# A change to a kernel

A Trainium2 kernel in raw Bass. Each change is traced through the code before it is run; then its result is given, and at the end why.

## The inputs

From the reference program:

~~~python
kernel_name = 'mk_metaformer_d2_conv_nhwc512_r4_d45907'
~~~

The reference program's inputs, by name, type and shape:

~~~text
x: float32 [8, 24, 24, 128]
L0_conv_wq_w: float32 [16, 128]
L0_conv_wq_b: float32 [16]
L0_conv_wk_w: float32 [16, 128]
L0_conv_wk_b: float32 [16]
L0_conv_wv_w: float32 [16, 128]
L0_conv_wv_b: float32 [16]
L0_conv_out_w: float32 [128, 16]
L0_conv_out_b: float32 [128]
L0_conv_w_bias_table: float32 [24, 24]
L0_ffn_router: float32 [128, 8]
L0_ffn_shared_gate: float32 [128, 64]
L0_ffn_shared_up: float32 [128, 64]
L0_ffn_shared_down: float32 [64, 128]
L0_ffn_W_gate: float32 [8, 128, 64]
L0_ffn_W_up: float32 [8, 128, 64]
L0_ffn_W_down: float32 [8, 64, 128]
L1_conv_Wq: float32 [128, 16]
L1_conv_Wk: float32 [128, 16]
L1_conv_Wv: float32 [128, 128]
L1_conv_gamma: float32 [1]
L1_ffn_switch_w: float32 [16, 128]
L1_ffn_switch_b: float32 [16]
L1_ffn_expert_w: float32 [16, 128, 128]
L1_ffn_expert_b: float32 [16, 128]
~~~

## The kernel

This version passes the check below. Parts that the changes do not touch are left out, as marked.

~~~python
from contextlib import ExitStack
import concourse.bass as bass
from concourse import mybir
F32 = mybir.dt.float32
F32R = mybir.dt.float32r
BF16 = mybir.dt.bfloat16
I32 = mybir.dt.int32
ALU = mybir.AluOpType
ACT = mybir.ActivationFunctionType
AX = mybir.AxisListType
B, S, C = 8, 24, 128
SS = S * S
N = B * SS
P = 128
NT = N // P
HID = 16
G96 = 4 * S
T96 = SS // G96
E2, H2 = 8, 64
NB2 = E2 // 2 + 1
E1 = 16
CAP = int(1.2 * N / E1)
SR = P
SLOTS = E1 * 3 * SR
GT = 9
CH = 3 * P
HALF = SS // 2
NB_SS = -(-SS // P)
EPS_C, EPS_T = 1e-6, 1e-5
K_ID, K_TRI, K_ONE, K_DIAG, K_SEL, K_SGN, K_PRI, K_EB = 0, 128, 256, 384, 480, 992, 994, 1026
K_N = K_EB + 16
K_COLS = K_N + NT
class Steps:
    def __init__(self, eng, sem):
        self.eng, self.sem, self.base, self.n = eng, sem, 0, 0
    def did(self, ins):
        ins.then_inc(self.sem, 1)
        self.n += 1
    def wait(self):
        self.eng.wait_ge(self.sem, self.base + self.n)
# ... lines 41 to 46 left out
def metaformer_kernel(nc, A, out):
    ctx = ExitStack()
    with ctx:
        def sb(name, shape, dt=F32):
            return ctx.enter_context(nc.sbuf_tensor(name, shape, dt))
        early, early_sems = ExitStack(), []
        def sem(name):
            early_sems.append(early.enter_context(nc.semaphore(name)))
            return early_sems[-1]
        def sems(name, n=2):
            return [sem(f"{name}{j}") for j in range(n)]
        def late_sem(name):
            return ctx.enter_context(nc.semaphore(name))
        def late_sems(name, n=2):
            return [late_sem(f"{name}{j}") for j in range(n)]
        R = sb("R", [P, NT, C])
        konst = sb("konst", [P, K_COLS])
        ident = konst[:, K_ID:K_ID + P]
        xn = [sb(f"xn{p}", [P, GT, C]) for p in range(2)]
        NG = NT // GT
        st_all = sb("st", [P, NG, GT, 6])
        sm_all = sb("sm", [P, NG, 6, GT])
        rstd_all = sb("rstd", [P, NG, GT])
        st, sm, rstd = ([a[:, g] for g in range(NG)] for a in (st_all, sm_all, rstd_all))
        xTf = [sb(f"xTf{p}", [P, CH]) for p in range(2)]
        wide0 = sb("wide0", [P, 2 * NB_SS * NB_SS * P])
        wide1 = sb("wide1", [P, N], F32R)
        wide2 = sb("wide2", [P, N], F32R)
        neg_half = sb("neg_half", [P, GT])
        psum = [ctx.enter_context(nc.psum_tensor(f"ps{j}", [P, 1024], F32)) for j in range(4)]
        bank = [psum[j // 2][:, (j % 2) * 512:(j % 2) * 512 + 512] for j in range(8)]
        slots = nc.dram_tensor("slots", [2 * SLOTS + N, C], F32, kind="Internal").ap()
# ... lines 79 to 82 left out
        def norm_moments(d, ins, n, p, rows, eps, var_ok, mean=0.5):
# ... lines 84 to 98 left out
        NORM_STEPS = 7
# ... lines 100 to 115 left out
        wd = sb("wd", [P, NB2, C])
        sel = sb("sel", [P, E2 // 2 * P], F32R)
# ... lines 118 to 124 left out
        W_QK, W_V = wcol, wcol + C
        ld = sem("ld")
        ld2 = sem("ld2")
        local = ExitStack()
        ctx.callback(local.close)
        def lsb(name, shape, dt=F32):
            return local.enter_context(nc.sbuf_tensor(name, shape, dt))
# ... lines 132 to 134 left out
        xall = stage1.enter_context(nc.sbuf_tensor("xall", [G96, B * T96, C], F32))
        NB1 = B * T96
        st1 = stage1.enter_context(nc.sbuf_tensor("st1", [G96, NB1, 6], F32))
        sm1 = stage1.enter_context(nc.sbuf_tensor("sm1", [G96, 4, NB1], F32))
        rstd1 = stage1.enter_context(nc.sbuf_tensor("rstd1", [G96, NB1], F32))
        half1 = stage1.enter_context(nc.sbuf_tensor("half1", [G96, 2 * T96], F32))
        scaled = [stage1.enter_context(nc.sbuf_tensor(f"scaled{j}", [G96, T96 * 3 * HID], F32)) for j in range(2)]
        centre = stage1.enter_context(nc.sbuf_tensor("centre", [P, P], F32))
        wc = stage1.enter_context(nc.sbuf_tensor("wc", [C, 3 * HID], F32))
        xaT = [wide0[:, p * SS:(p + 1) * SS] for p in range(2)]
        KB = (4, 5, 6)
        xa_in = sems("xa_in", B)
        xaT_ps, xaT_ok, var_ok, rstd_ok, kvq_ps, scl_ok, kvq_ok, wc_ps, wc_ok, cen = (
            sem(n) for n in "xaT_ps xaT_ok var_ok rstd_ok kvq_ps scl_ok kvq_ok wc_ps wc_ok cen".split())
        dve1, msk = sem("dve1"), sem("msk")
        wo0 = sem("wo0")
        ldi, ldw, ldb = sem("ldi"), sem("ldw"), sem("ldb")
        LOADS2 = 9
        ldt, ldk, ldo, ldr, lds = (sem(n) for n in "ldt ldk ldo ldr lds".split())
        with nc.Block() as block:
            @block.sync
            def _(sp):
                for b in range(B):
                    sp.dma_start(xall[:, T96 * b:T96 * (b + 1), :],
                                 A["x"][b].rearrange("(t r) w c -> (r w) t c", r=4)).then_inc(xa_in[b], 16)
                    if b == 0:
                        sp.dma_start(ident, A["konst"][:, K_ID:K_ID + P]).then_inc(ldi, 16)
                        sp.dma_start(wkvq[:], A["wkvq"]).then_inc(ldw, 16)
                    if b == 2:
                        sp.dma_start(bkvq[:], A["bkvq"].to_broadcast([G96, T96 * 3 * HID])).then_inc(ldb, 16)
                for k in range(4):
                    sp.dma_start(tabT[k * S:(k + 1) * S, :], A["tabT"]).then_inc(ldt, 16)
                sp.dma_start(konst[:, K_ID + P:], A["konst"][:, K_ID + P:]).then_inc(ldk, 16)
                sp.wait_ge(wo0, 1)
                sp.dma_start(wo[0:HID, :], A["woT"]).then_inc(ldo, 16)
                sp.dma_start(wo[32:33, :], A["ob"].rearrange("(o c) -> o c", o=1)).then_inc(ldo, 16)
                sp.dma_start(R[:], A["x"].rearrange("b h w c -> (b h w) c").rearrange(
                    "(t p) c -> p t c", p=P)).then_inc(ldr, 16)
                sp.dma_start(wstage[:], A["wstage"]).then_inc(lds, 16)
            @block.gpsimd
            def _(pool):
                nc.gpsimd.memset(wo[:], 0.0).then_inc(wo0, 1)
                nc.gpsimd.memset(neg_half[:], -0.5).then_inc(msk, 1)
                nc.gpsimd.memset(half1[:], -0.5).then_inc(msk, 1)
                nc.gpsimd.memset(wide0[0:33, 2 * SS:N], 1.0).then_inc(msk, 1)
                pool.wait_ge(msk, 3)
                def add_bias(b):
                    pool.wait_ge(scl_ok, b + 1)
                    nc.gpsimd.tensor_tensor(kvq[:, b], scaled[b % 2][:].rearrange("p (t d) -> p t d", t=T96),
                                            bkvq[:].rearrange("p (t d) -> p t d", t=T96), ALU.add).then_inc(kvq_ok, 1)
                for i in range(B // 2):
                    at = slice(2 * T96 * i, 2 * T96 * (i + 1))
                    pool.wait_ge(var_ok, i + 1)
                    nc.gpsimd.tensor_tensor(rstd1[:, at], sm1[:, 3, at], half1[:], ALU.pow).then_inc(rstd_ok, 1)
                    if i == 0:
                        pool.wait_ge(ldb, 16)
                    else:
                        add_bias(2 * i - 2)
                        add_bias(2 * i - 1)
                add_bias(B - 2)
                add_bias(B - 1)
            @block.vector
            def _(dve):
                d = Steps(dve, dve1)
                def variances(i):
                    for b in (2 * i, 2 * i + 1):
                        dve.wait_ge(xa_in[b], 16)
                        for t in range(T96 * b, T96 * (b + 1)):
                            ins = nc.vector.bn_stats(st1[:, t, :], xall[:, t, :])
                    d.did(ins)
                    d.wait()
                    at = slice(2 * T96 * i, 2 * T96 * (i + 1))
                    d.did(nc.vector.tensor_tensor(sm1[:, 0, at], st1[:, at, 1], st1[:, at, 4], ALU.subtract))
                    d.did(nc.vector.tensor_tensor(sm1[:, 1, at], st1[:, at, 2], st1[:, at, 5], ALU.add))
                    d.wait()
                    d.did(nc.vector.tensor_tensor(sm1[:, 2, at], sm1[:, 0, at], sm1[:, 0, at], ALU.mult))
                    d.wait()
                    d.did(nc.vector.scalar_tensor_tensor(sm1[:, 2, at], sm1[:, 2, at], C / 4.0, sm1[:, 1, at],
                                                         ALU.mult, ALU.add))
                    d.wait()
                    nc.vector.tensor_scalar(sm1[:, 3, at], sm1[:, 2, at], 1.0 / C, EPS_C,
                                            ALU.mult, ALU.add).then_inc(var_ok, 1)
                def scale(b):
                    dve.wait_ge(rstd_ok, b // 2 + 1)
                    dve.wait_ge(kvq_ps, b + 1)
                    if b >= 2:
                        dve.wait_ge(kvq_ok, b - 1)
                    nc.vector.tensor_tensor(scaled[b % 2][:].rearrange("p (t d) -> p t d", t=T96),
                                            bank[KB[b % 3]][:G96, :T96 * 3 * HID].rearrange("p (t d) -> p t d", t=T96),
                                            rstd1[:, T96 * b:T96 * (b + 1)].unsqueeze(2).to_broadcast([G96, T96, 3 * HID]),
                                            ALU.mult).then_inc(scl_ok, 1)
                dve.wait_ge(ldi, 16)
                nc.vector.tensor_scalar(centre[:], ident, -1.0 / C, None, ALU.add).then_inc(cen, 1)
                variances(0)
                variances(1)
                scale(0)
                scale(1)
                variances(2)
                scale(2)
                scale(3)
                variances(3)
                for b in range(4, B):
                    scale(b)
            @block.tensor
            def _(pe):
                def transposes1(b):
                    p = b % 2
                    pe.wait_ge(xa_in[b], 16)
                    if b >= 2:
                        pe.wait_ge(xaT_ok, b - 1)
                    for t in range(T96):
                        last = nc.tensor.transpose(
                            psum[p][:, (t // 3) * 512 + (t % 3) * G96:(t // 3) * 512 + (t % 3) * G96 + G96],
                            xall[:, T96 * b + t, :], ident[:G96, :G96])
                    last.then_inc(xaT_ps, 1)
                def project(b):
                    pe.wait_ge(xaT_ok, b + 1)
                    if b >= 3:
                        pe.wait_ge(scl_ok, b - 2)
                    o = bank[KB[b % 3]]
                    for t in range(T96):
                        last = nc.tensor.matmul(o[:G96, t * 3 * HID:(t + 1) * 3 * HID],
                                                xaT[b % 2][:, t * G96:(t + 1) * G96], wc[:],
                                                start=True, stop=True)
                    last.then_inc(kvq_ps, 1)
                pe.wait_ge(ldi, 16)
                transposes1(0)
                pe.wait_ge(ldw, 16)
                pe.wait_ge(cen, 1)
                nc.tensor.matmul(bank[7][:, :3 * HID], centre[:], wkvq[:], start=True, stop=True).then_inc(wc_ps, 1)
                transposes1(1)
                pe.wait_ge(wc_ok, 1)
                for b in range(B):
                    project(b)
                    if b + 2 < B:
                        transposes1(b + 2)
            @block.scalar
            def _(act):
                def copy1(b):
                    act.wait_ge(xaT_ps, b + 1)
                    if b >= 2:
                        act.wait_ge(kvq_ps, b - 1)
                    nc.scalar.activation(xaT[b % 2].rearrange("c (h n) -> c h n", h=2),
                                         psum[b % 2][:].rearrange("c (h n) -> c h n", h=2)[:, :, :HALF],
                                         ACT.Copy).then_inc(xaT_ok, 1)
                copy1(0)
                act.wait_ge(wc_ps, 1)
                nc.scalar.activation(wc[:], bank[7][:, :3 * HID], ACT.Copy).then_inc(wc_ok, 1)
                for b in range(1, B):
                    copy1(b)
        stage1.close()
        TD = T96 * HID
# ... lines 287 to 294 left out
        mix_ps, qTs, y_ok, tok_ps, tok_ok, ones2 = (sem(n) for n in "mix_ps qTs y_ok tok_ps tok_ok ones2".split())
        y_in = sems("y_in")
        TOK = (6, 7, 0, 1)
# ... lines 298 to 300 left out
        def btd(a):
            return a[:].rearrange("p b (t d) -> p b t d", t=T96)
        def half(a, h):
            return a[:, 4 * h:4 * h + 4].rearrange("p b (t d) -> p b t d", t=T96)
        var3, rs3, dve3, nm3 = (sem(n) for n in "var3 rs3 dve3 nm3".split())
        xn3 = sems("xn3")
        nmr3 = [lsb(f"nmr3_{g}", [P, GT]) for g in range(2)]
        with nc.Block() as block:
            @block.vector
            def _(dve):
                d = Steps(dve, dve2)
                f = Steps(dve, dve3)
                def stats3(n):
                    dve.wait_ge(tok_ok, n + 1)
                    for t in range(3 * n, 3 * n + 3):
                        ins = nc.vector.bn_stats(st[t // GT][:, t % GT, :], R[:, t, :])
                    if n % 3 == 2:
                        norm_moments(f, ins, GT, n // 3, P, EPS_T, var3, mean=-0.5 if n < 6 else 0.5)
                d.did(nc.vector.tensor_reduce(kx[:], kv4[:, :, :, 0, :].rearrange("p b t d -> p t d b"), AX.X, ALU.max))
                d.wait()
                for h in range(2):
                    nc.vector.tensor_tensor(half(ek, h), kv4[:, 4 * h:4 * h + 4, :, 0, :],
                                            kx[:].unsqueeze(1).to_broadcast([G96, 4, T96, HID]),
                                            ALU.subtract).then_inc(ksub, 1)
                dve.wait_ge(eqs, 1)
                d.did(nc.vector.tensor_scalar(eq[:], eq[:], 1.0, None, ALU.add))
                dve.wait_ge(tab, 1)
                dve.wait_ge(ldk, 16)
                nc.vector.tensor_tensor(Wmix[:].rearrange("p (k i) -> p k i", k=4),
                                        konst[:G96, K_DIAG:K_DIAG + G96].rearrange("p (k i) -> p k i", k=4),
                                        tabT[:].unsqueeze(1).to_broadcast([G96, 4, S]), ALU.mult).then_inc(wmix, 1)
                for h in range(2):
                    dve.wait_ge(eks, h + 1)
                    nc.vector.tensor_tensor(half(ekv, h), half(ek, h), kv4[:, 4 * h:4 * h + 4, :, 1, :],
                                            ALU.mult).then_inc(ekvs, 1)
                for h in range(2):
                    m = mt[:, 2 * h:2 * h + 2]
                    dve.wait_ge(qTs, h + 1)
                    d.did(nc.vector.tensor_tensor(m[:, 1], bank[3 * h][:TD, :CH], m[:, 0], ALU.mult))
                    d.wait()
                    d.did(nc.vector.reciprocal(m[:, 0], m[:, 1]))
                    d.wait()
                    nc.vector.tensor_tensor(y[h][:], bank[3 * h + 1][:TD, :CH], m[:, 0], ALU.mult).then_inc(y_ok, 1)
                dve.wait_ge(split_h, 1)
                dve.wait_ge(ldr, 16)
                nc.vector.tensor_tensor(gu_w[1][:], wstage[:], gu_w[0][:].bitcast(F32), ALU.subtract)
                for i in range(2):
                    for j in range(NT // 6):
                        n = NT // 6 * i + j
                        dve.wait_ge(tok_ps, n + 1)
                        nc.vector.tensor_tensor(R[:, 3 * n:3 * n + 3, :], R[:, 3 * n:3 * n + 3, :],
                                                bank[TOK[n % len(TOK)]][:, :CH].rearrange("p (t c) -> p t c", c=C),
                                                ALU.add).then_inc(tok_ok, 1)
                        if n:
                            stats3(n - 1)
                stats3(NT // 3 - 1)
            @block.scalar
            def _(act):
                act.wait_ge(ldt, 64)
                nc.scalar.activation(tabT[:], tabT[:], ACT.Exp).then_inc(tab, 1)
                nc.scalar.activation(btd(eq), kv4[:, :, :, 2, :], ACT.Exp, scale=-1.0).then_inc(eqs, 1)
                for h in range(2):
                    act.wait_ge(ksub, h + 1)
                    nc.scalar.activation(ek[:, 4 * h:4 * h + 4], ek[:, 4 * h:4 * h + 4], ACT.Exp).then_inc(eks, 1)
                for h in range(2):
                    act.wait_ge(mix_ps, h + 1)
                    nc.scalar.activation(mt[:, 2 * h], bank[3 * h + 2][:TD, :CH], ACT.Copy).then_inc(qTs, 1)
                act.wait_ge(ones2, 1)
                for h in range(2):
                    act.wait_ge(y_ok, h + 1)
                    for t in range(1, T96, 2):
                        to = ytok[0:HID, :].rearrange("d (b t n) -> d b t n", b=B, t=T96)
                        act.dma_start(to[:, 4 * h:4 * h + 4, t, :],
                                      y[h][t * HID:(t + 1) * HID, :].rearrange("d (b n) -> d b n", b=4)
                                      ).then_inc(y_in[h], 16)
                    if h == 0:
                        act.wait_ge(lds, 16)
                        nc.scalar.activation(gu_w[0][:], wstage[:], ACT.Copy).then_inc(split_h, 1)
                for g in range(2):
                    act.wait_ge(nm3, g + 1)
                    for t in range(GT):
                        ins = nc.scalar.activation(xn[g][:, t, :], R[:, GT * g + t, :], ACT.Identity,
                                                   bias=nmr3[g][:, t:t + 1], scale=rstd[g][:, t:t + 1])
                        if t % 3 == 2:
                            ins.then_inc(xn3[g], 1)
            @block.gpsimd
            def _(pool):
                nc.gpsimd.memset(ytok[:, :2 * SS], 1.0).then_inc(ones2, 1)
                for g in range(NG):
                    pool.wait_ge(var3, g + 1)
                    norm_rstd(GT, g, P, rs3)
                    if g < 2:
                        pool.wait_ge(rs3, g + 1)
                        nc.gpsimd.tensor_tensor(nmr3[g][:], sm[g][:, 4, :], rstd[g][:], ALU.mult).then_inc(nm3, 1)
            @block.sync
            def _(sp):
                sp.dma_start(wd[:, 0:NB2 - 1, :], A["wd"].rearrange("(k p) c -> p k c", p=P)).then_inc(ld2, 16)
                sp.dma_start(wd[0:H2, NB2 - 1, :], A["wd_s"]).then_inc(ld2, 16)
                sp.dma_start(rt2[:], A["rt2"]).then_inc(ld2, 16)
                sp.wait_ge(ones2, 1)
                for h in range(2):
                    sp.wait_ge(y_ok, h + 1)
                    for t in range(0, T96, 2):
                        to = ytok[0:HID, :].rearrange("d (b t n) -> d b t n", b=B, t=T96)
                        sp.dma_start(to[:, 4 * h:4 * h + 4, t, :],
                                     y[h][t * HID:(t + 1) * HID, :].rearrange("d (b n) -> d b n", b=4)
                                     ).then_inc(y_in[h], 16)
                sp.dma_start(rt1[:], A["rt1"]).then_inc(ld2, 16)
                sp.dma_start(rb1[:], A["rb1"].rearrange("(o e) -> o e", o=1).to_broadcast([P, E1])).then_inc(ld2, 16)
                sp.dma_start(gam[:], A["gam"].rearrange("(o e) -> o e", o=1).to_broadcast([P, 1])).then_inc(ld2, 16)
                sp.dma_start(ew[:], A["ew"]).then_inc(ld2, 16)
                sp.dma_start(eb[:], A["eb"].rearrange("(o e) c -> o e c", o=1).to_broadcast([P, E1, C])).then_inc(ld2, 16)
                sp.dma_start(ebr[:], A["eb"]).then_inc(ld2, 16)
                sp.wait_ge(ld2, 16 * LOADS2)
            @block.tensor
            def _(pe):
                pe.wait_ge(wmix, 1)
                pe.wait_ge(dve2, 2)
                for h in range(2):
                    pe.wait_ge(ekvs, h + 1)
                    for b in range(4):
                        at = slice(b * G96, (b + 1) * G96)
                        nc.tensor.matmul(bank[3 * h][:TD, at], ek[:, 4 * h + b], Wmix[:], start=True, stop=True)
                        nc.tensor.matmul(bank[3 * h + 1][:TD, at], ekv[:, 4 * h + b], Wmix[:], start=True, stop=True)
                        last = nc.tensor.transpose(bank[3 * h + 2][:TD, at], eq[:, 4 * h + b], ident[:G96, :G96])
                    last.then_inc(mix_ps, 1)
                pe.wait_ge(ldo, 32)
                for h in range(2):
                    pe.wait_ge(y_in[h], 16 * T96)
                    for j in range(NT // 6):
                        n = NT // 6 * h + j
                        if n >= len(TOK):
                            pe.wait_ge(tok_ok, n - len(TOK) + 1)
                        for t in range(3):
                            last = nc.tensor.matmul(bank[TOK[n % len(TOK)]][:, t * P:(t + 1) * P],
                                                    ytok[:, (3 * n + t) * P:(3 * n + t + 1) * P], wo[:],
                                                    start=True, stop=True)
                        last.then_inc(tok_ps, 1)
        local.close()
        TRIPS3 = NG // 2
        BEFORE = 2
        var5, rs5, xn5, dve5, k0 = (late_sem(n) for n in "var5 rs5 xn5 dve5 k0".split())
        V = [sb(f"V{p}", [P, NB_SS, C + 1]) for p in range(2)]
        Q = [sb(f"Q{p}", [97, NB_SS * P], F32R) for p in range(3)]
        K = [sb(f"K{p}", [97, NB_SS * P], F32R) for p in range(3)]
        carry = sb("carry", [P, 2, E1])
        lg2 = sb("lg2", [P, NT, E2])
        mx = [sb(f"mx{p}", [P, NB_SS - 1 + P]) for p in range(2)]
        pt_tiles = [wide0[:, p * NB_SS * NB_SS * P:(p + 1) * NB_SS * NB_SS * P].rearrange("j (k i) -> j k i", k=NB_SS)
                    for p in range(2)]
        nomax = sb("nomax", [33, SS])
        local = ExitStack()
        ctx.callback(local.close)
        xTH, xTL = wide1, wide2
        lm3, lg3 = sems("lm3"), sems("lg3")
        tr3, xt3, xl3 = (sem(n) for n in "tr3 xt3 xl3".split())
        dve3b, ex3, spl3, cps3, cH3, cL3, cz3, sl3, wz3 = (
            sem(n) for n in "dve3b ex3 spl3 cps3 cH3 cL3 cz3 sl3 wz3".split())
        cT = lsb("cT", [P, N], F32R)
        CB = [0, 1, 4, 5, 6, 7]
        TB = 4
        TH = NT // 2
        EARLY = TH // TB
        d8, ex8 = ([a[:, h * TH:(h + 1) * TH] for h in range(2)] for a in (
            lsb("d8", [P, NT, E2]), lsb("ex8", [P, NT, E2])))
        weights = lsb("weights", [P, NT, E2])
        w8 = [lsb(f"w8_{k}", [P, TH, E2]) for k in range(3)]
        col = [lsb(f"col{k}", [P, TH]) for k in range(2)]
        TOP2_STEPS = 15
        def wide(c):
            return c[:].unsqueeze(2).to_broadcast([P, TH, E2])
        def first_max(d, v, oh, tmp, m):
            pri = konst[:, K_PRI:K_PRI + E2].unsqueeze(1).to_broadcast([P, TH, E2])
            d.did(nc.vector.tensor_tensor(tmp[:], v, wide(m), ALU.is_equal))
            d.wait()
            d.did(nc.vector.tensor_tensor(tmp[:], tmp[:], pri, ALU.mult))
            d.wait()
            d.did(nc.vector.tensor_reduce(m[:], tmp[:], AX.X, ALU.max))
            d.wait()
            d.did(nc.vector.tensor_tensor(oh[:], tmp[:], wide(m), ALU.is_equal))
            d.wait()
        def choose(d, h):
            lg = lg2[:, h * TH:(h + 1) * TH, :]
            d.did(nc.vector.tensor_reduce(col[0][:], lg, AX.X, ALU.max))
            d.wait()
            nc.vector.tensor_tensor(d8[h], lg, wide(col[0]), ALU.subtract).then_inc(sl3, 1)
            first_max(d, lg, w8[0], w8[2], col[0])
            d.eng.wait_ge(sl3, h + 1)
            d.did(nc.vector.scalar_tensor_tensor(lg, w8[0][:], -1.0e30, d8[h], ALU.mult, ALU.add))
            d.wait()
            d.did(nc.vector.tensor_reduce(col[1][:], lg, AX.X, ALU.max))
            d.wait()
            first_max(d, lg, w8[1], w8[2], col[1])
            d.did(nc.vector.tensor_tensor(w8[0][:], w8[0][:], w8[1][:], ALU.add))
        def weigh(d, h):
            d.eng.wait_ge(ex3, h + 1)
            d.did(nc.vector.tensor_reduce(col[0][:], ex8[h], AX.X, ALU.add))
            d.wait()
            d.did(nc.vector.reciprocal(col[1][:], col[0][:]))
            d.did(nc.vector.tensor_tensor(w8[1][:], w8[0][:], ex8[h], ALU.mult))
            d.wait()
            nc.vector.tensor_tensor(weights[:, h * TH:(h + 1) * TH], w8[1][:], wide(col[1]),
                                    ALU.mult).then_inc(spl3, 1)
        with nc.Block() as block:
            @block.gpsimd
            def _(pool):
                nc.gpsimd.memset(wd[H2:P, NB2 - 1, :], 0.0).then_inc(wz3, 1)
                pool.wait_ge(wz3, 1)
                nc.gpsimd.memset(cT[:].bitcast(F32), 0.0).then_inc(cz3, 1)
            @block.vector
            def _(dve):
                def apply(g):
                    dve.wait_ge(rs3, g + 1)
                    dve.wait_ge(tr3, 3 * (g - 1))
                    for t in range(GT):
                        ins = nc.vector.tensor_scalar(xn[g % 2][:, t, :], R[:, GT * g + t, :], sm[g][:, 4, t:t + 1],
                                                      rstd[g][:, t:t + 1], ALU.subtract, ALU.mult)
                        if t % 3 == 2:
                            ins.then_inc(xn3[g % 2], 1)
                def low_halves3(g):
                    for u in range(3 * g, 3 * g + 3):
                        dve.wait_ge(xt3, u + 1)
                        at = slice(CH * u, CH * (u + 1))
                        nc.vector.tensor_tensor(xTL[:, at], bank[CB[u % 6]][:, :CH], xTH[:, at].bitcast(F32),
                                                ALU.subtract).then_inc(xl3, 1)
                def keep_logits(g):
                    u = 3 * g + 2
                    dve.wait_ge(lm3[u % 2], u // 2 + 1)
                    nc.vector.tensor_copy(lg2[:, GT * g:GT * (g + 1), :],
                                          bank[2 + g % 2][:, :GT * E2].rearrange("p (t e) -> p t e", e=E2)
                                          ).then_inc(lg3[g % 2], 1)
                low_halves3(0)
                apply(2)
                low_halves3(1)
                keep_logits(0)
                apply(3)
                keep_logits(1)
                dve.wait_ge(lg3[1], 1)
                d = Steps(dve, dve3b)
                choose(d, 0)
                for g in range(2, NG):
                    low_halves3(g)
                    keep_logits(g)
                weigh(d, 0)
                assert d.n == TOP2_STEPS, d.n
            @block.scalar
            def _(act):
                for i in range(TRIPS3):
                    for u in range(6):
                        q, n = u % 2, 3 * i + u // 2
                        act.wait_ge(tr3, 6 * i + u + 1)
                        if n:
                            act.wait_ge(lm3[q], n)
                        nc.scalar.activation(xTf[q][:], bank[CB[u]][:, :CH], ACT.Copy)
                        nc.scalar.activation(xTH[:, slice(CH * (6 * i + u), CH * (6 * i + u + 1))], bank[CB[u]][:, :CH],
                                             ACT.Copy).then_inc(xt3, 1)
                act.wait_ge(sl3, 1)
                nc.scalar.activation(ex8[0], d8[0], ACT.Exp).then_inc(ex3, 1)
                nc.scalar.activation(sel[:], konst[:, K_SEL:K_SEL + E2 * H2], ACT.Copy)
            @block.tensor
            def _(pe):
                def logits(i, u):
                    q = u % 2
                    pe.wait_ge(xt3, 6 * i + u + 1)
                    if u % 3 == 0 and i:
                        pe.wait_ge(lg3[u // 3], i)
                    for t in range(3):
                        k = 3 * (u % 3) + t
                        last = nc.tensor.matmul(bank[2 + u // 3][:, k * E2:(k + 1) * E2], xTf[q][:, t * P:(t + 1) * P],
                                                rt2[:], start=True, stop=True)
                    last.then_inc(lm3[q], 1)
                for i in range(TRIPS3):
                    for u in range(6):
                        pe.wait_ge(xn3[u // 3], 3 * i + u % 3 + 1)
                        if i:
                            pe.wait_ge(xl3, u + 1)
                        for t in range(3):
                            last = nc.tensor.transpose(bank[CB[u]][:, t * P:(t + 1) * P],
                                                       xn[u // 3][:, 3 * (u % 3) + t, :], ident)
                        last.then_inc(tr3, 1)
                        if u:
                            logits(i, u - 1)
                    logits(i, 5)
        with nc.Block() as block:
            @block.vector
            def _(dve):
                d = Steps(dve, dve3b)
                d.n = TOP2_STEPS
                choose(d, 1)
                weigh(d, 1)
                for b in range(NT // TB):
                    dve.wait_ge(cH3, b + 1)
                    at = slice(b * TB * P, (b + 1) * TB * P)
                    nc.vector.tensor_tensor(cT[32:32 + E2, at], bank[b % 8][:E2, :], cT[0:E2, at].bitcast(F32),
                                            ALU.subtract).then_inc(cL3, 1)
            @block.scalar
            def _(act):
                def high_weights(first, end):
                    for b in range(first, end):
                        act.wait_ge(cps3, b + 1)
                        nc.scalar.activation(cT[0:E2, b * TB * P:(b + 1) * TB * P], bank[b % 8][:E2, :],
                                             ACT.Copy).then_inc(cH3, 1)
                act.wait_ge(cz3, 1)
                high_weights(0, EARLY)
                act.wait_ge(sl3, 2)
                nc.scalar.activation(ex8[1], d8[1], ACT.Exp).then_inc(ex3, 1)
                high_weights(EARLY, NT // TB)
            @block.tensor
            def _(pe):
                for b in range(NT // TB):
                    if b == EARLY:
                        pe.wait_ge(spl3, 2)
                    if b >= 8:
                        pe.wait_ge(cL3, b - 7)
                    for t in range(TB):
                        last = nc.tensor.transpose(bank[b % 8][:E2, t * P:(t + 1) * P], weights[:, b * TB + t, :], ident)
                    last.then_inc(cps3, 1)
        s4 = [lsb(f"s4_{q}", [P, CH]) for q in range(2)]
        t4 = [lsb(f"t4_{q}", [P, CH]) for q in range(2)]
# ... lines 620 to 625 left out
        ZFILLS = SLOTS // (SR * 12) + NT // 12
        TRIPS = N // CH // 2
        UB = 2 * NB2
        UPT = 2 * (NB2 - 1)
        UPS = NB2 - 1
# ... lines 631 to 636 left out
            def _(pool):
                nc.gpsimd.memset(zrow[:], 0.0).then_inc(z4, 1)
                z = Steps(pool, k0)
                firsts = [(K[q][:], 0.0) for q in range(3)] + [(Q[q][64:97, :], 0.0) for q in range(3)]
                firsts += [(Q[q][r:r + 1, :], -1.0) for q in range(3) for r in (64, 96)]
                firsts += [(Q[q][:, SS:], 0.0) for q in range(3)]
                firsts += [(V[p][64:P, NB_SS - 1, :C], 0.0) for p in range(2)]
                firsts += [(V[p][:, :, C:C + 1], 1.0) for p in range(2)] + [(carry[:], 0.0)]
                firsts += [(mx[p][:], 0.0) for p in range(2)] + [(nomax[:], 0.0)]
                firsts += [(pt_tiles[p][64:P, NB_SS - 1, :], 0.0) for p in range(2)]
                firsts += [(pt_tiles[0][:, :, SS:], 0.0), (pt_tiles[1][:, :, :P - SS % P], 0.0)]
                for ap, value in firsts:
                    z.did(nc.gpsimd.memset(ap.bitcast(F32), value))
                    z.wait()
                for g in range(BEFORE):
                    pool.wait_ge(var5, g + 1)
                    norm_rstd(GT, g, P, rs5)
            @block.sync
            def _(sp):
                sp.wait_ge(z4, 1)
                for k in range(SLOTS // (SR * 12)):
                    sp.dma_start(slots[k * SR * 12:(k + 1) * SR * 12, :].rearrange("(p t) c -> p t c", t=12),
                                 zrow[:SR]).then_inc(zf4, 16)
                for k in range(NT // 12):
                    first = SLOTS + k * P * 12
                    sp.dma_start(slots[first:first + P * 12, :].rearrange("(p t) c -> p t c", t=12),
                                 zrow[:]).then_inc(zf4, 16)
                sp.wait_ge(zf4, 16 * ZFILLS)
# ... lines 665 to 725 left out
            def _(act):
                def silu(i, u):
                    q, n = use(i, u)
                    r = rows(u % NB2)
                    act.wait_ge(g_ps[q], n + 1)
                    act.wait_ge(h_ok[q], n)
                    nc.scalar.activation(s4[q][:r], bank[q][:r, :CH], ACT.Silu).then_inc(s_ok[q], 1)
                def trip(i, final):
                    for u in range(UB):
                        if u + 1 < UB:
                            silu(i, u + 1)
                        elif not final:
                            silu(i + 1, 0)
                        if u % NB2 == NB2 - 1:
                            p = u // NB2
                            q, n = use(i, u)
                            act.wait_ge(dn[q], n + 1)
                            act.wait_ge(zt[p], i)
                            nc.scalar.activation(y4[p][:], bank[5 + p][:, :CH], ACT.Copy).then_inc(yS[p], 1)
                silu(0, 0)
                trip(0, False)
                with act.Fori(1, TRIPS - 1) as i:
                    trip(i, False)
                trip(TRIPS - 1, True)
# ... lines 750 to 805 left out
        GN = GT * P
        JB = [(k * P, min(P, SS - k * P)) for k in range(NB_SS)]
        PT = pt_tiles
        PT_AT = [0, P - SS % P]
        hT, lT = wide1, wide2
        SPLIT = 3
        LAST = B + 5
        gidx = sb("gidx", [P, NT], I32)
        prob = sb("prob", [P, NT])
        local = ExitStack()
# ... lines 816 to 822 left out
        oh = [lsb(f"oh{p}", [P, GT, E1], BF16) for p in range(2)]
        lg = [lsb(f"lg{p}", [P, GT, E1]) for p in range(2)]
# ... lines 825 to 838 left out
        NBANK = 4
        ROUTED = NG - 1
        DENSE = tuple(range(GT * ROUTED, NT))
        NXE, NYE = 9, 6
# ... lines 843 to 854 left out
        NPART = NT // 3
# ... lines 856 to 931 left out
            def _(sp):
                for done in early_sems:
                    sp.sem_clear(done)
                for n in range(B):
                    q = n % 3
                    sp.wait_ge(st_ok, n + 1)
                    if n >= 3:
                        sp.wait_ge(et_ps, NB_SS * (n - 2))
                    sp.dma_start(Q[q][0:64, :SS].bitcast(F32), sQK[n % 2][0:64, :].bitcast(F32)).then_inc(qk_in[n % 2], 16)
                    sp.dma_start(K[q][0:64, :SS].bitcast(F32), sQK[n % 2][64:128, :].bitcast(F32)).then_inc(
                        qk_in[n % 2], 16)
                    if n >= 3:
                        sp.dma_start(K[q][64:97, :SS].bitcast(F32), nomax[:]).then_inc(no_max, 16)
                sp.wait_ge(sc6[0], 16 * GT * 2)
                sp.wait_ge(sc6[1], 16 * GT)
                for e in range(E1):
                    if e >= NXE:
                        sp.wait_ge(tr7, e - NXE + 1)
                    sp.dma_start(xe[e % NXE][:], rows_in[e]).then_inc(in7[e], 16)
                for part in range(ROUTED * 3):
                    at = slice(3 * part, 3 * part + 3)
                    sp.wait_ge(r8, part + 1)
                    sp.dma_start(out_t[:, at, :], R[:, at, :]).then_inc(o8, 16)
                for c in range(3):
                    at = slice(GT * ROUTED + 3 * c, GT * ROUTED + 3 * c + 3)
                    sp.wait_ge(d8o, c + 1)
                    sp.dma_start(out_t[:, at, :], R[:, at, :]).then_inc(o8, 16)
                sp.wait_ge(o8, 16 * NPART)
# ... lines 960 to 1351 left out
                def logits(g, c):
                    pe.wait_ge(l_xt, 3 * g + c + 1)
                    for t in range(3):
                        last = nc.tensor.matmul(l_bank(g, c)[:, CH + t * E1:CH + (t + 1) * E1],
                                                router_in(g, c)[:, t * P:(t + 1) * P], rt1[:], start=True, stop=True)
                    last.then_inc(l_ps, 1)
# ... lines 1358 to 1470 left out
def lay_out(inputs):
# ... lines 1472 to 1475 left out
    qk = [np.tile(g["L1_conv_Wq"], (1, 4)), np.tile(g["L1_conv_Wk"], (1, 4))]
    return {
# ... lines 1478 to 1480 left out
        "bkvq": np.tile(np.concatenate([g[f"L0_conv_w{n}_b"] for n in "kvq"]), T96)[None],
# ... lines 1482 to 1494 left out
def kernel(**inputs):
# ... lines 1496 to 1500 left out
    A = {n[3:]: nc.dram_tensor(n, a.shape, mybir.dt.from_np(a.dtype), kind="ExternalInput").ap()
         for n, a in arrays.items()}
    out = nc.dram_tensor("out", (B, S, S, C), F32, kind="ExternalOutput").ap()
# ... lines 1504 to 1507 left out
~~~

## The check

Each version is built for the chip and then run in the instruction-level simulator with its race detector on. The run must end, and the outputs must be finite and agree with the reference within bounds. A version can fail by a data race, a semaphore race, a deadlock, NaN or inf, wrong values, a read of memory that it has not written, or a refusal by the build. The simulator fills memory that was never written with NaN and refuses most reads of bytes that still belong to an earlier tile.

## Change 1, to the kernel above

~~~diff
--- before.py
+++ after.py
@@ -147,7 +147,7 @@
         xaT_ps, xaT_ok, var_ok, rstd_ok, kvq_ps, scl_ok, kvq_ok, wc_ps, wc_ok, cen = (
             sem(n) for n in "xaT_ps xaT_ok var_ok rstd_ok kvq_ps scl_ok kvq_ok wc_ps wc_ok cen".split())
         dve1, msk = sem("dve1"), sem("msk")
-        wo0 = sem("wo0")
+        wo0, wz3 = sem("wo0"), sem("wz3")
         ldi, ldw, ldb = sem("ldi"), sem("ldw"), sem("ldb")
         LOADS2 = 9
         ldt, ldk, ldo, ldr, lds = (sem(n) for n in "ldt ldk ldo ldr lds".split())
@@ -174,6 +174,8 @@
             @block.gpsimd
             def _(pool):
                 nc.gpsimd.memset(wo[:], 0.0).then_inc(wo0, 1)
+                nc.gpsimd.memset(wd[H2:P, NB2 - 1, :], 0.0).then_inc(wz3, 1)
+                pool.wait_ge(wz3, 1)
                 nc.gpsimd.memset(neg_half[:], -0.5).then_inc(msk, 1)
                 nc.gpsimd.memset(half1[:], -0.5).then_inc(msk, 1)
                 nc.gpsimd.memset(wide0[0:33, 2 * SS:N], 1.0).then_inc(msk, 1)
@@ -305,6 +307,58 @@
         var3, rs3, dve3, nm3 = (sem(n) for n in "var3 rs3 dve3 nm3".split())
         xn3 = sems("xn3")
         nmr3 = [lsb(f"nmr3_{g}", [P, GT]) for g in range(2)]
+        TRIPS3 = NG // 2
+        xTH, xTL = wide1, wide2
+        lm3, lg3 = sems("lm3"), sems("lg3")
+        tr3, xt3, xl3 = (sem(n) for n in "tr3 xt3 xl3".split())
+        dve3b, ex3, spl3, cps3, cH3, cL3, cz3, sl3 = (
+            sem(n) for n in "dve3b ex3 spl3 cps3 cH3 cL3 cz3 sl3".split())
+        CB = [4, 5, 6, 7, 0, 1]
+        TB = 4
+        TH = NT // 2
+        EARLY = TH // TB
+        chosen = wide0[:, N:N + 4 * NT * E2].rearrange("p (x t e) -> p x t e", x=4, e=E2)
+        lg2, weights = chosen[:, 0], chosen[:, 1]
+        d8, ex8 = ([chosen[:, x, h * TH:(h + 1) * TH] for h in range(2)] for x in (2, 3))
+        after = N + 4 * NT * E2
+        w8 = [wide0[:, after + k * TH * E2:after + (k + 1) * TH * E2].rearrange("p (t e) -> p t e", e=E2) for k in range(3)]
+        after += 3 * TH * E2
+        col = [wide0[:, after + k * TH:after + (k + 1) * TH] for k in range(2)]
+        TOP2_STEPS = 15
+        def wide(c):
+            return c[:].unsqueeze(2).to_broadcast([P, TH, E2])
+        def first_max(d, v, oh, tmp, m):
+            pri = konst[:, K_PRI:K_PRI + E2].unsqueeze(1).to_broadcast([P, TH, E2])
+            d.did(nc.vector.tensor_tensor(tmp[:], v, wide(m), ALU.is_equal))
+            d.wait()
+            d.did(nc.vector.tensor_tensor(tmp[:], tmp[:], pri, ALU.mult))
+            d.wait()
+            d.did(nc.vector.tensor_reduce(m[:], tmp[:], AX.X, ALU.max))
+            d.wait()
+            d.did(nc.vector.tensor_tensor(oh[:], tmp[:], wide(m), ALU.is_equal))
+            d.wait()
+        def choose(d, h):
+            lg = lg2[:, h * TH:(h + 1) * TH, :]
+            d.did(nc.vector.tensor_reduce(col[0][:], lg, AX.X, ALU.max))
+            d.wait()
+            nc.vector.tensor_tensor(d8[h], lg, wide(col[0]), ALU.subtract).then_inc(sl3, 1)
+            first_max(d, lg, w8[0], w8[2], col[0])
+            d.eng.wait_ge(sl3, h + 1)
+            d.did(nc.vector.scalar_tensor_tensor(lg, w8[0][:], -1.0e30, d8[h], ALU.mult, ALU.add))
+            d.wait()
+            d.did(nc.vector.tensor_reduce(col[1][:], lg, AX.X, ALU.max))
+            d.wait()
+            first_max(d, lg, w8[1], w8[2], col[1])
+            d.did(nc.vector.tensor_tensor(w8[0][:], w8[0][:], w8[1][:], ALU.add))
+        def weigh(d, h):
+            d.eng.wait_ge(ex3, h + 1)
+            d.did(nc.vector.tensor_reduce(col[0][:], ex8[h], AX.X, ALU.add))
+            d.wait()
+            d.did(nc.vector.reciprocal(col[1][:], col[0][:]))
+            d.did(nc.vector.tensor_tensor(w8[1][:], w8[0][:], ex8[h], ALU.mult))
+            d.wait()
+            nc.vector.tensor_tensor(weights[:, h * TH:(h + 1) * TH], w8[1][:], wide(col[1]),
+                                    ALU.mult).then_inc(spl3, 1)
         with nc.Block() as block:
             @block.vector
             def _(dve):
@@ -354,6 +408,40 @@
                         if n:
                             stats3(n - 1)
                 stats3(NT // 3 - 1)
+                def apply(g):
+                    dve.wait_ge(rs3, g + 1)
+                    dve.wait_ge(tr3, 3 * (g - 1))
+                    for t in range(GT):
+                        ins = nc.vector.tensor_scalar(xn[g % 2][:, t, :], R[:, GT * g + t, :], sm[g][:, 4, t:t + 1],
+                                                      rstd[g][:, t:t + 1], ALU.subtract, ALU.mult)
+                        if t % 3 == 2:
+                            ins.then_inc(xn3[g % 2], 1)
+                def low_halves3(g):
+                    for u in range(3 * g, 3 * g + 3):
+                        dve.wait_ge(xt3, u + 1)
+                        at = slice(CH * u, CH * (u + 1))
+                        nc.vector.tensor_tensor(xTL[:, at], bank[CB[u % 6]][:, :CH], xTH[:, at].bitcast(F32),
+                                                ALU.subtract).then_inc(xl3, 1)
+                def keep_logits(g):
+                    u = 3 * g + 2
+                    dve.wait_ge(lm3[u % 2], u // 2 + 1)
+                    nc.vector.tensor_copy(lg2[:, GT * g:GT * (g + 1), :],
+                                          bank[2 + g % 2][:, :GT * E2].rearrange("p (t e) -> p t e", e=E2)
+                                          ).then_inc(lg3[g % 2], 1)
+                low_halves3(0)
+                apply(2)
+                low_halves3(1)
+                keep_logits(0)
+                apply(3)
+                keep_logits(1)
+                dve.wait_ge(lg3[1], 1)
+                d = Steps(dve, dve3b)
+                choose(d, 0)
+                for g in range(2, NG):
+                    low_halves3(g)
+                    keep_logits(g)
+                weigh(d, 0)
+                assert d.n == TOP2_STEPS, d.n
             @block.scalar
             def _(act):
                 act.wait_ge(ldt, 64)
@@ -383,6 +471,18 @@
                                                    bias=nmr3[g][:, t:t + 1], scale=rstd[g][:, t:t + 1])
                         if t % 3 == 2:
                             ins.then_inc(xn3[g], 1)
+                for i in range(TRIPS3):
+                    for u in range(6):
+                        q, n = u % 2, 3 * i + u // 2
+                        act.wait_ge(tr3, 6 * i + u + 1)
+                        if n:
+                            act.wait_ge(lm3[q], n)
+                        nc.scalar.activation(xTf[q][:], bank[CB[u]][:, :CH], ACT.Copy)
+                        nc.scalar.activation(xTH[:, slice(CH * (6 * i + u), CH * (6 * i + u + 1))], bank[CB[u]][:, :CH],
+                                             ACT.Copy).then_inc(xt3, 1)
+                act.wait_ge(sl3, 1)
+                nc.scalar.activation(ex8[0], d8[0], ACT.Exp).then_inc(ex3, 1)
+                nc.scalar.activation(sel[:], konst[:, K_SEL:K_SEL + E2 * H2], ACT.Copy)
             @block.gpsimd
             def _(pool):
                 nc.gpsimd.memset(ytok[:, :2 * SS], 1.0).then_inc(ones2, 1)
@@ -436,129 +536,6 @@
                                                     ytok[:, (3 * n + t) * P:(3 * n + t + 1) * P], wo[:],
                                                     start=True, stop=True)
                         last.then_inc(tok_ps, 1)
-        local.close()
-        TRIPS3 = NG // 2
-        BEFORE = 2
-        var5, rs5, xn5, dve5, k0 = (late_sem(n) for n in "var5 rs5 xn5 dve5 k0".split())
-        V = [sb(f"V{p}", [P, NB_SS, C + 1]) for p in range(2)]
-        Q = [sb(f"Q{p}", [97, NB_SS * P], F32R) for p in range(3)]
-        K = [sb(f"K{p}", [97, NB_SS * P], F32R) for p in range(3)]
-        carry = sb("carry", [P, 2, E1])
-        lg2 = sb("lg2", [P, NT, E2])
-        mx = [sb(f"mx{p}", [P, NB_SS - 1 + P]) for p in range(2)]
-        pt_tiles = [wide0[:, p * NB_SS * NB_SS * P:(p + 1) * NB_SS * NB_SS * P].rearrange("j (k i) -> j k i", k=NB_SS)
-                    for p in range(2)]
-        nomax = sb("nomax", [33, SS])
-        local = ExitStack()
-        ctx.callback(local.close)
-        xTH, xTL = wide1, wide2
-        lm3, lg3 = sems("lm3"), sems("lg3")
-        tr3, xt3, xl3 = (sem(n) for n in "tr3 xt3 xl3".split())
-        dve3b, ex3, spl3, cps3, cH3, cL3, cz3, sl3, wz3 = (
-            sem(n) for n in "dve3b ex3 spl3 cps3 cH3 cL3 cz3 sl3 wz3".split())
-        cT = lsb("cT", [P, N], F32R)
-        CB = [0, 1, 4, 5, 6, 7]
-        TB = 4
-        TH = NT // 2
-        EARLY = TH // TB
-        d8, ex8 = ([a[:, h * TH:(h + 1) * TH] for h in range(2)] for a in (
-            lsb("d8", [P, NT, E2]), lsb("ex8", [P, NT, E2])))
-        weights = lsb("weights", [P, NT, E2])
-        w8 = [lsb(f"w8_{k}", [P, TH, E2]) for k in range(3)]
-        col = [lsb(f"col{k}", [P, TH]) for k in range(2)]
-        TOP2_STEPS = 15
-        def wide(c):
-            return c[:].unsqueeze(2).to_broadcast([P, TH, E2])
-        def first_max(d, v, oh, tmp, m):
-            pri = konst[:, K_PRI:K_PRI + E2].unsqueeze(1).to_broadcast([P, TH, E2])
-            d.did(nc.vector.tensor_tensor(tmp[:], v, wide(m), ALU.is_equal))
-            d.wait()
-            d.did(nc.vector.tensor_tensor(tmp[:], tmp[:], pri, ALU.mult))
-            d.wait()
-            d.did(nc.vector.tensor_reduce(m[:], tmp[:], AX.X, ALU.max))
-            d.wait()
-            d.did(nc.vector.tensor_tensor(oh[:], tmp[:], wide(m), ALU.is_equal))
-            d.wait()
-        def choose(d, h):
-            lg = lg2[:, h * TH:(h + 1) * TH, :]
-            d.did(nc.vector.tensor_reduce(col[0][:], lg, AX.X, ALU.max))
-            d.wait()
-            nc.vector.tensor_tensor(d8[h], lg, wide(col[0]), ALU.subtract).then_inc(sl3, 1)
-            first_max(d, lg, w8[0], w8[2], col[0])
-            d.eng.wait_ge(sl3, h + 1)
-            d.did(nc.vector.scalar_tensor_tensor(lg, w8[0][:], -1.0e30, d8[h], ALU.mult, ALU.add))
-            d.wait()
-            d.did(nc.vector.tensor_reduce(col[1][:], lg, AX.X, ALU.max))
-            d.wait()
-            first_max(d, lg, w8[1], w8[2], col[1])
-            d.did(nc.vector.tensor_tensor(w8[0][:], w8[0][:], w8[1][:], ALU.add))
-        def weigh(d, h):
-            d.eng.wait_ge(ex3, h + 1)
-            d.did(nc.vector.tensor_reduce(col[0][:], ex8[h], AX.X, ALU.add))
-            d.wait()
-            d.did(nc.vector.reciprocal(col[1][:], col[0][:]))
-            d.did(nc.vector.tensor_tensor(w8[1][:], w8[0][:], ex8[h], ALU.mult))
-            d.wait()
-            nc.vector.tensor_tensor(weights[:, h * TH:(h + 1) * TH], w8[1][:], wide(col[1]),
-                                    ALU.mult).then_inc(spl3, 1)
-        with nc.Block() as block:
-            @block.gpsimd
-            def _(pool):
-                nc.gpsimd.memset(wd[H2:P, NB2 - 1, :], 0.0).then_inc(wz3, 1)
-                pool.wait_ge(wz3, 1)
-                nc.gpsimd.memset(cT[:].bitcast(F32), 0.0).then_inc(cz3, 1)
-            @block.vector
-            def _(dve):
-                def apply(g):
-                    dve.wait_ge(rs3, g + 1)
-                    dve.wait_ge(tr3, 3 * (g - 1))
-                    for t in range(GT):
-                        ins = nc.vector.tensor_scalar(xn[g % 2][:, t, :], R[:, GT * g + t, :], sm[g][:, 4, t:t + 1],
-                                                      rstd[g][:, t:t + 1], ALU.subtract, ALU.mult)
-                        if t % 3 == 2:
-                            ins.then_inc(xn3[g % 2], 1)
-                def low_halves3(g):
-                    for u in range(3 * g, 3 * g + 3):
-                        dve.wait_ge(xt3, u + 1)
-                        at = slice(CH * u, CH * (u + 1))
-                        nc.vector.tensor_tensor(xTL[:, at], bank[CB[u % 6]][:, :CH], xTH[:, at].bitcast(F32),
-                                                ALU.subtract).then_inc(xl3, 1)
-                def keep_logits(g):
-                    u = 3 * g + 2
-                    dve.wait_ge(lm3[u % 2], u // 2 + 1)
-                    nc.vector.tensor_copy(lg2[:, GT * g:GT * (g + 1), :],
-                                          bank[2 + g % 2][:, :GT * E2].rearrange("p (t e) -> p t e", e=E2)
-                                          ).then_inc(lg3[g % 2], 1)
-                low_halves3(0)
-                apply(2)
-                low_halves3(1)
-                keep_logits(0)
-                apply(3)
-                keep_logits(1)
-                dve.wait_ge(lg3[1], 1)
-                d = Steps(dve, dve3b)
-                choose(d, 0)
-                for g in range(2, NG):
-                    low_halves3(g)
-                    keep_logits(g)
-                weigh(d, 0)
-                assert d.n == TOP2_STEPS, d.n
-            @block.scalar
-            def _(act):
-                for i in range(TRIPS3):
-                    for u in range(6):
-                        q, n = u % 2, 3 * i + u // 2
-                        act.wait_ge(tr3, 6 * i + u + 1)
-                        if n:
-                            act.wait_ge(lm3[q], n)
-                        nc.scalar.activation(xTf[q][:], bank[CB[u]][:, :CH], ACT.Copy)
-                        nc.scalar.activation(xTH[:, slice(CH * (6 * i + u), CH * (6 * i + u + 1))], bank[CB[u]][:, :CH],
-                                             ACT.Copy).then_inc(xt3, 1)
-                act.wait_ge(sl3, 1)
-                nc.scalar.activation(ex8[0], d8[0], ACT.Exp).then_inc(ex3, 1)
-                nc.scalar.activation(sel[:], konst[:, K_SEL:K_SEL + E2 * H2], ACT.Copy)
-            @block.tensor
-            def _(pe):
                 def logits(i, u):
                     q = u % 2
                     pe.wait_ge(xt3, 6 * i + u + 1)
@@ -574,6 +551,8 @@
                         pe.wait_ge(xn3[u // 3], 3 * i + u % 3 + 1)
                         if i:
                             pe.wait_ge(xl3, u + 1)
+                        elif CB[u] in TOK:
+                            pe.wait_ge(tok_ok, NT // 3 - len(TOK) + 1 + TOK.index(CB[u]))
                         for t in range(3):
                             last = nc.tensor.transpose(bank[CB[u]][:, t * P:(t + 1) * P],
                                                        xn[u // 3][:, 3 * (u % 3) + t, :], ident)
@@ -581,6 +560,20 @@
                         if u:
                             logits(i, u - 1)
                     logits(i, 5)
+        local.close()
+        BEFORE = 2
+        var5, rs5, xn5, dve5, k0 = (late_sem(n) for n in "var5 rs5 xn5 dve5 k0".split())
+        V = [sb(f"V{p}", [P, NB_SS, C + 1]) for p in range(2)]
+        Q = [sb(f"Q{p}", [97, NB_SS * P], F32R) for p in range(3)]
+        K = [sb(f"K{p}", [97, NB_SS * P], F32R) for p in range(3)]
+        carry = sb("carry", [P, 2, E1])
+        mx = [sb(f"mx{p}", [P, NB_SS - 1 + P]) for p in range(2)]
+        pt_tiles = [wide0[:, p * NB_SS * NB_SS * P:(p + 1) * NB_SS * NB_SS * P].rearrange("j (k i) -> j k i", k=NB_SS)
+                    for p in range(2)]
+        nomax = sb("nomax", [33, SS])
+        local = ExitStack()
+        ctx.callback(local.close)
+        cT = lsb("cT", [P, N], F32R)
         with nc.Block() as block:
             @block.vector
             def _(dve):
@@ -593,6 +586,10 @@
                     at = slice(b * TB * P, (b + 1) * TB * P)
                     nc.vector.tensor_tensor(cT[32:32 + E2, at], bank[b % 8][:E2, :], cT[0:E2, at].bitcast(F32),
                                             ALU.subtract).then_inc(cL3, 1)
+            @block.gpsimd
+            def _(pool):
+                nc.gpsimd.memset(cT[:, :TH * P].bitcast(F32), 0.0).then_inc(cz3, 1)
+                nc.gpsimd.memset(cT[:, TH * P:].bitcast(F32), 0.0).then_inc(cz3, 1)
             @block.scalar
             def _(act):
                 def high_weights(first, end):
@@ -602,6 +599,7 @@
                                              ACT.Copy).then_inc(cH3, 1)
                 act.wait_ge(cz3, 1)
                 high_weights(0, EARLY)
+                act.wait_ge(cz3, 2)
                 act.wait_ge(sl3, 2)
                 nc.scalar.activation(ex8[1], d8[1], ACT.Exp).then_inc(ex3, 1)
                 high_weights(EARLY, NT // TB)
~~~

### Trace

1. Hunks in order.
- Names: `wz3` moves up beside `wo0`.
- Stage 1 Pool: the memset of `wd[H2:P, NB2 - 1, :]` and its wait move here.
- Stage 2 preamble: `TRIPS3`, `xTH, xTL`, the semaphores, `CB = [4, 5, 6, 7, 0, 1]`, the helpers; `lg2`, `weights`, `d8`, `ex8`, `w8` and `col` become views of `wide0` from column N.
- DVE, ACT and PE: the bodies of the former router block are appended to the stage 2 bodies. The block boundary between them disappears.
- PE gains `elif CB[u] in TOK: pe.wait_ge(tok_ok, ...)`.
- `local.close()`, `V`, `Q`, `K`, `carry`, `mx`, `nomax` and `cT` come after the merged block; the old allocations go.
- The weights block: Pool clears `cT` in two parts, and ACT waits `cz3` 1, then 2.

2. Sizes. SS=576, N=4608, NT=36, NB_SS=5, NG=4, TRIPS3=2. `wide0` has 2*5*5*128 = 6400 columns. `chosen` takes 4*36*8 = 1152, columns 4608 to 5760. `w8` takes 3*18*8 = 432, up to 6192; `col` takes 36, up to 6228. This fits. The printed fill `wide0[0:33, 2 * SS:N]` and `xaT` (columns 0 to 1151) stay below 4608. The definition of `ytok` is left out; its uses reach column N at most. SBUF use shrinks, so no sum is needed.

3. Is the moved `wd` memset safe? It writes partitions 64 to 127. The stage 2 DMA `wd[0:H2, NB2 - 1, :]` writes 0 to 63, and the others write indices below NB2-1. Pool waits `wz3`. Disjoint.

4. Banks of the first trip. Transposes go to 4, 5, 6, 7, 0, 1. Bank 6 is last used by token group 8, 7 by 9, 0 by 10, 1 by 11. The new wait gives 12-4+1+0 = 9 for bank 6, then 10, 11, 12. `tok_ok` reaches n+1 when group n has been added, so each wait matches exactly.
Banks 4 and 5 held the h=1 mix outputs. DVE reads bank 4 before `y_ok` 2, and ACT reads 5 before `qTs` 2, which DVE awaits before that `y_ok`. PE passed `y_in[1]`, which follows `y_ok` 2. Logit banks 2 and 3 had their last readers in the same chain. No bank conflict remains.

5. Second trip. PE waits `xl3` >= u+1. DVE issues `low_halves3(u)` after `xt3` >= u+1, and ACT posts `xt3` on the second of two reads of that bank; the Trainium skill, page on PSUM, calls the ScalarE queue strict FIFO. Both readers are thus finished. For logit banks, `pe.wait_ge(lg3[u // 3], 1)` follows `keep_logits(0)` or `keep_logits(1)`.

6. Can the merged streams deadlock? PE finishes token groups, then waits `xn3[0]` 1. ACT posts it after `nm3` 1, which needs `var3` 1 from the stats of groups 0 to 2. DVE runs through `stats3(11)` without needing `tr3`. PE u=5 waits `tok_ok` 12, which DVE posts before `stats3(10)`. Then `low_halves3(0)` waits `xt3` 1 to 3, `apply(2)` waits `tr3` 3, and `keep_logits(0)` waits `lm3[0]` 2, given by u=0 and u=2. `apply(3)` waits `tr3` 6; PE reaches u=5 with `xn3[1]` 3 and `tok_ok` 12. The last trip: `lm3[1]` 6 comes from u=11. No cycle.

7. Is `sm[g][:, 4, :]` ordered for `apply`? `norm_moments` is left out, but Pool reads the same column for g<2 after `rs3`, itself behind `var3`. `apply` waits `rs3` g+1. R columns pass `tok_ok` in `stats3`. xn[0] is rewritten after `tr3` 3. Closed by these waits.

8. Which loads, formerly separated by the block end, are now read inside the block that issues them? `konst` K_PRI: DVE waits `ldk` 16 early. K_SEL on ACT: after `sl3` 1, posted by DVE after `ldk`. `ident`: already used. `rt2`: PE's `logits` passes `rt2[:]` as the moving operand. Its load is `sp.dma_start(rt2[:], A["rt2"]).then_inc(ld2, 16)` in the same block, third on the SP stream.

9. Who orders that load before `logits(0, 0)`? PE's waits in the merged body are `wmix`, `dve2`, `ekvs`, `ldo`, `y_in`, `tok_ok`, `xn3`, `xl3`, `xt3`, `lg3`. None is `ld2`. The only `ld2` wait is `sp.wait_ge(ld2, 16 * LOADS2)` at the end of SP's body, over nine loads (wd, wd_s, rt2, rt1, rb1, gam, ew, eb, ebr). Before the change, the block's end carried that wait to PE; now `logits` sits before it. DVE, ACT and Pool printed lines have no `ld2` wait either, so no transitive chain exists through them.

10. Does `y_in` cover it indirectly? SP issues the `y` DMAs with t = 0, 2, 4 after the `rt2` DMA, and PE waits `y_in[0]` >= 96. Yet SP does not wait for `ld2` between them. The Trainium skill's DMA page says completion is not FIFO per issuing engine, and that a later DMA's full semaphore says nothing of an earlier DMA's other engines; only the DMA's own completion count orders a reader. So the `rt2` write and the PE read are unordered. In time the load is likely to have landed long before, so values may be right, but a race detector judges order.

11. Remaining places. `cT`: the first memset covers columns 0 to 2303, and `high_weights(0, 4)` writes 0 to 2047 after `cz3` 1; group 4 covers 2048 to 2559 after `cz3` 2. DVE's rows 32 to 39 follow `cH3`. Closed. `wide1` and `wide2` are now written inside stage 2; whether `ek`, `eq`, `wstage` or others lie there is in left-out lines. Any reader of `lg2` after the weights block would likewise be in left-out lines. The second half of `lg2`, and `d8[1]`, are used in the next block before Pool's `pt_tiles` fills, which stand in a later block.

12. Weighing. Banks, token waits, capacity and progress close. One fault stands: the `rt2` load and its first read in `logits(0, 0)` have no ordering edge, since the sole `ld2` wait is on SP after the point of use. The expected failure is a data race on `rt2`. The doubt is whether the detector treats one issuing queue as ordered, in which case `y_in` would hide it.

Verdict before the run: it fails with a data race (chance of passing: 17 in 100).

### Result

The version passed the check. It also gave the right result on a Trainium2 chip.

## Why change 1 passed

A near version failed with a data race:

~~~text
RaceCondition: Serialization hazard (Pool instruction with Q7 core 0 writing SBUF partitions 64-79 then Pool instruction with Q7 core 4 writing SBUF partitions 64-79): the earlier instruction is Pool instruction #6 and engine Pool is only synchronized with Pool instructions through #4 when the current instruction issues; two Q7 cores both reading, or both writing, the same 16 SBUF partitions at the same time can corrupt data and hang the Pool engine (seen on trn2 hardware). Make the Pool engine wait for the earlier instruction's completion before it issues the current one.
Earlier instruction:
[cut]
~~~

From that version to this one:

~~~diff
--- before.py
+++ after.py
@@ -176,4 +176,5 @@
                 nc.gpsimd.memset(wo[:], 0.0).then_inc(wo0, 1)
                 nc.gpsimd.memset(wd[H2:P, NB2 - 1, :], 0.0).then_inc(wz3, 1)
+                pool.wait_ge(wz3, 1)
                 nc.gpsimd.memset(neg_half[:], -0.5).then_inc(msk, 1)
                 nc.gpsimd.memset(half1[:], -0.5).then_inc(msk, 1)
~~~

Two places could have broken.

First, the moved fill. `nc.gpsimd.memset(wd[H2:P, NB2 - 1, :], 0.0)` starts at partition 64. Q7 cores are counted from the operand's start, so core 0 writes partitions 64-79. The next memset, `neg_half[:]`, starts at 0, so its core 4 writes 64-79. The message forbids two cores writing the same 16 partitions without a completion wait. `pool.wait_ge(wz3, 1)` between the two gives that wait. The near version lacks only this line, and its message names these cores and partitions; the pair is likely these two memsets. The original kernel had the same wait before the `cT` memset. The two new `cT` memsets both start at 0, so each core keeps its own partitions.

Second, `rt2[:]`, now read in the block that loads it. SP issues that load before its `y` copies, and PE waits `y_in[h]` for `16 * T96` = 96, so all six copies are complete. Each copy has 16 as its slowest dimension on both sides, so k = 16. The Trainium skill's DMA page says a semaphore increment is a strongly ordered write, landing after every earlier write from that SDMA engine. All 16 engines have therefore finished their shares of `rt2`. That this is how the checker orders it is likely; no run isolates it.

The trace in hindsight. The forecast was wrong. Step 10 went wrong: it took "completion is not FIFO per issuing engine" as covering every pair, though the page's case is a later k = 1 DMA after a k = 16 one. It never computed k for `y[h][t * HID:(t + 1) * HID, :]` and `to[:, 4 * h:4 * h + 4, t, :]`. With `HID = 16`, k is 16, and the strongly ordered increments cover the earlier `rt2` writes. What step 9 says of the `ld2` waits is true; the missing edge and the race in step 12 rest on step 10 and fall with it.

Step 3 quoted the decisive wait only in passing: "Pool waits `wz3`. Disjoint." It compared the memset with the DMAs into `wd` and not with its Pool neighbour `neg_half[:]`, which starts at another partition. `H2 = 64` and `neg_half`'s shape `[P, GT]` show the core overlap. The counts in steps 2, 4 and 6 hold.

To carry over. When a Pool memset with a nonzero start partition is moved, check its new Pool neighbours for shared 16-partition groups and a completion wait between them. When a DMA's own wait is gone, compute k of a later awaited DMA from the same queue before calling the load unordered: a k = 16 copy's full count covers earlier writes on all 16 engines.
